# A change to a kernel

A Trainium2 kernel in Tile. Each change is traced through the code before it is run; then its result is given, and at the end why.

## The inputs

The reference program's inputs, by name, type and shape:

~~~text
x: float32 [3125, 128]
src: int32 [103125]
dst: int32 [103125]
edge_attr_4: float32 [103125, 4]
edge_weight: float32 [103125]
L0_gnn_W1: float32 [128, 128]
L0_gnn_as1: float32 [4, 32]
L0_gnn_ad1: float32 [4, 32]
L0_gnn_b1: float32 [128]
L0_gnn_W2: float32 [128, 128]
L0_gnn_as2: float32 [4, 32]
L0_gnn_ad2: float32 [4, 32]
L0_gnn_b2: float32 [128]
L0_gnn_W3: float32 [128, 512]
L0_gnn_as3: float32 [4, 128]
L0_gnn_ad3: float32 [4, 128]
L0_gnn_b3: float32 [128]
L1_gnn_w1: float32 [128, 512]
L1_gnn_b1: float32 [512]
L1_gnn_w2: float32 [512, 128]
L1_gnn_b2: float32 [128]
L1_gnn_gamma: float32 [128]
L1_gnn_beta: float32 [128]
L2_gnn_Wk: float32 [6, 128, 128]
L2_gnn_bk: float32 [6, 128]
L2_gnn_bias: float32 [128]
L3_gnn_W_edge: float32 [4, 128, 128]
L3_gnn_b_edge: float32 [4, 128]
L3_gnn_W_ih: float32 [384, 128]
L3_gnn_W_hh: float32 [384, 128]
L3_gnn_b_ih: float32 [384]
L3_gnn_b_hh: float32 [384]
~~~

## The kernel

This version passes the check below. Parts that the changes do not touch are left out, as marked.

~~~python
# ... lines 1 to 5 stand in the diff
from concourse import mybir
from concourse._compat import with_exitstack
F32 = mybir.dt.float32
BF16 = mybir.dt.bfloat16
F16 = mybir.dt.float16
F32R = mybir.dt.float32r
# ... lines 12 to 17 stand in the diff
PSUM = bass.MemoryType.PSUM
DRAM = bass.MemoryType.DRAM
N = 3125
E = 103125
P = 128
NT = 25
NP = NT * P
EP = 125
EC = E // P
ER = E - P * EC
CH = 275
NCH = E // CH
SL = 64
CW = 448
QB = 16
QG = 8
# ... lines 34 to 39 stand in the diff
    def at(self, step, fn):
        self.todo[max(step, self.now + 0.01)].append(fn)
    def stages(self, gen, step, gap=1):
        def go(t):
            if next(gen, self) is not self:
                self.at(t + gap, lambda: go(t + gap))
        self.at(step, lambda: go(step))
    def run(self, step):
        self.now = step
        for k in sorted(k for k in self.todo if k <= step):
            for fn in self.todo.pop(k):
                fn()
    def items(self, step):
        self.now = step
        return [fn for k in sorted(k for k in self.todo if k <= step) for fn in self.todo.pop(k)]
    def finish(self):
        while self.todo:
            self.run(min(self.todo))
class Gnn:
    def __init__(self, ctx, tc, ins, out, dbg=None):
        self.ctx, self.tc, self.nc, self.i, self.out = ctx, tc, tc.nc, ins, out
        self.dbg = dbg or {}
    def consts(self):
# ... lines 63 to 69 stand in the diff
        self.identb = cp.tile([P, P], BF16, name="identb")
        nc.vector.tensor_scalar(self.identb, jp, 0.0, None, op0=OP.is_equal)
        self.identr = cp.tile([P, P], F32R, name="identr")
        nc.vector.tensor_copy(self.identr, self.identf)
        jm = jp.bitcast(I32)[:, 0:32]
        nc.vector.tensor_scalar(jm, jm, 31, None, op0=OP.bitwise_and)
        self.quads = cp.tile([P, 32], F32, name="quads")
# ... lines 77 to 82 stand in the diff
        nc.gpsimd.iota(self.nid, pattern=[[P, NT]], base=0, channel_multiplier=1,
                       allow_small_or_imprecise_dtypes=True)
        self.iol = cp.tile([P, P], BF16, name="iol")
        nc.gpsimd.iota(self.iol, pattern=[[1, P]], base=1, channel_multiplier=0,
                       allow_small_or_imprecise_dtypes=True)
        self.ioa = cp.tile([P, 26], BF16, name="ioa")
        nc.gpsimd.iota(self.ioa, pattern=[[1, 26]], base=0, channel_multiplier=0,
                       allow_small_or_imprecise_dtypes=True)
        self.xT = cp.tile([P, NP], F32, name="xT")
        self.cnt = cp.tile([P, NT], F32, name="cnt")
        self.sw = cp.tile([P, NT], F32, name="sw")
    def by_lane(self, q, t, ap):
        w = [1] * (len(ap.shape) - 1)
        q.dma_start(t[:, 0:EC], ap[0:P * EC].rearrange("(p c) k -> p c k" if w else "(p c) -> p c", c=EC))
        q.dma_start(t[0:ER, EC:EC + 1], ap[P * EC:E].rearrange("(p c) k -> p c k" if w else "(p c) -> p c", c=1))
    def edges(self, ep, pp):
        nc, tc, i = self.nc, self.tc, self.i
        dp = self.dp
        self.rec = dp.tile([-(-(E + SL) // SL), SL, 4], F32, name="rec")
        recf = self.rec.rearrange("r s w -> (r s) w")
        self.AT = dp.tile([NC7, P, 7, NT, SL], U16, name="AT")
        V = nc.vector
        W = EC + 1
        self.k0 = self.cp.tile([P, NT], F32, name="k0")
        self.k0i = self.cp.tile([P, NT], I32, name="k0i")
        st = ep.tile([1, NCH], I32, name="st")
        nc.sync.dma_start(st, bass.AP(tensor=i["dst"].tensor, offset=i["dst"].offset, ap=[[0, 1], [CH, NCH]]))
# ... lines 110 to 130 left out
        def starts(t0, t1):
            scr = ep.tile([P, NCH], F32, name="scr")
            for t in range(t0, t1):
                V.tensor_scalar(scr, crow, self.nid[:, t:t + 1], 0.0, op0=OP.is_lt, op1=OP.add,
                                accum_out=kc[:, t:t + 1])
# ... lines 136 to 138 left out
        lo = ep.tile([P, W], I32, name="lo")
        V.tensor_scalar(lo, si, 127, None, op0=OP.bitwise_and)
        nc.scalar.activation(rb[:, :, 0], lo, AF.Copy, bias=1.0)
        hi = ep.tile([P, W], I32, name="hi")
        V.tensor_scalar(hi, si, 7, None, op0=OP.logical_shift_right)
# ... lines 144 to 156 left out
        V.tensor_tensor(sel, m01, m23, op=OP.is_ge)
        V.tensor_scalar(s1, s1, 15.0, 1.0, op0=OP.mult, op1=OP.add)
        V.tensor_scalar(s3, s3, 3840.0, 256.0, op0=OP.mult, op1=OP.add)
        V.tensor_tensor(s1, s1, sel, op=OP.mult)
        V.scalar_tensor_tensor(s3, sel, 0.5, s3, op0=OP.is_lt, op1=OP.mult)
# ... lines 162 to 169 left out
    def build_pools(self, ctx):
        tc = self.tc
        self.bp = ctx.enter_context(tc.tile_pool(name="build", bufs=2))
        self.bps = ctx.enter_context(tc.tile_pool(name="buildp", bufs=2, space=PSUM))
    def first(self, t):
        nc, V = self.nc, self.nc.vector
        rows = self.i["dst"].rearrange("(k c) -> k c", c=CH)
        g = self.bp.tile([P, CH], I32, name="g2", bufs=2)
        nc.gpsimd.indirect_dma_start(out=g, out_offset=None, in_=rows,
                                     in_offset=bass.IndirectOffsetOnAxis(ap=self.k0i[:, t:t + 1], axis=0))
        yield
        scr = self.bp.tile([P, CH], BF16, name="scr2")
# ... lines 182 to 187 left out
        nc.gpsimd.indirect_dma_start(out=self.ell[t], out_offset=None, in_=self.rec,
                                     in_offset=bass.IndirectOffsetOnAxis(ap=fi, axis=1))
    def keys(self, t):
        nc, V = self.nc, self.nc.vector
# ... lines 192 to 195 left out
        V.tensor_scalar(va, rf[:, :, 2], self.nid[:, t:t + 1], 0.0, op0=OP.is_equal, op1=OP.add,
                        accum_out=self.cnt[:, t:t + 1])
# ... lines 198 to 200 left out
        V.scalar_tensor_tensor(ws, rf[:, :, 3], 1.0, va, op0=OP.mult, op1=OP.mult,
                               accum_out=self.sw[:, t:t + 1])
# ... lines 203 to 211 left out
    def onehots(self, t, b0):
        V = self.nc.vector
        kk = self.kk[t]
        ks = slice(b0, b0 + QB)
# ... lines 216 to 236 left out
        ps = self.bps.tile([P, 2, 512], F32, name="bd", bufs=2)
# ... lines 238 to 284 left out
        nb = N // P
# ... lines 286 to 289 left out
        for t0 in range(0, NT, 4):
# ... lines 291 to 297 left out
        lo, hi = c * CW, c * CW + CS[c]
# ... lines 299 to 307 left out
        self.nc.scalar.dma_start(t, bass.AP(tensor=ap.tensor, offset=ap.offset, ap=[[0, P], [1, n]]))
# ... lines 309 to 323 left out
    def logit_weights(self, lp, wp):
        nc, V = self.nc, self.nc.vector
        self.W, self.wuv, self.uv = {}, {}, {}
        for L in (1, 2, 3):
# ... lines 328 to 333 left out
            for k, nm in enumerate(("as", "ad")):
# ... lines 335 to 337 left out
                V.tensor_reduce(self.wuv[L][:, 4 * k:4 * k + 4], tmp.rearrange("p (h c) -> p h c", h=4),
                                axis=AX.X, op=OP.add)
        self.level(self.W[3].rearrange("p (h c) -> p h c", h=4), 4, wp.tile([P, 4], F32, name="m3"))
    def level(self, w, n, m):
        V = self.nc.vector
        V.tensor_reduce(m, w, axis=AX.X, op=OP.add)
# ... lines 344 to 354 left out
    def halves(self, pool, src, name, bufs=1):
        V = self.nc.vector
        o = []
        hi = pool.tile(list(src.shape), I32, name=name + "h", bufs=bufs)
# ... lines 359 to 361 left out
        lo = pool.tile(list(src.shape), F32R, name=name + "l", bufs=bufs)
        V.tensor_tensor(lo, src, hi.bitcast(F32), op=OP.subtract)
        return hr, lo
    def logits(self, L, gp, pool_js):
        nc, V = self.nc, self.nc.vector
# ... lines 367 to 372 left out
        nc.tensor.matmul(pt, mm, self.identf, start=True, stop=True)
        m1 = gp.tile([8, 1], F32, name="m1")
        V.tensor_reduce(m1, pt, axis=AX.X, op=OP.max)
# ... lines 376 to 390 left out
        V.tensor_tensor(e, e, b(4), op=OP.min)
        V.tensor_tensor(e, e, b(0), op=OP.add)
# ... lines 393 to 397 left out
        V.tensor_tensor(d, d, b(8), op=OP.add)
# ... lines 399 to 410 left out
    def cast(self, pd, c, r, rows, h=0):
        m_ = rows.stop - rows.start
        for k, (o, l0, m) in enumerate(self.wins(c)):
# ... lines 414 to 417 left out
    def gat(self, L, h_, gp, pp, plan, pool_js, heads, chunk, nb, start, ahead=2, before=lambda: None):
        nc, V = self.nc, self.nc.vector
# ... lines 420 to 423 left out
        for k in range(2):
# ... lines 425 to 429 left out
            td.append(self.dp.tile([4, NP], F32, name=f"td{L}{k}"))
            nc.sync.dma_start(td[k].rearrange("h (t p) -> (h t) p", p=P), tr)
        xp = gp.tile([P, NT, 4, C], F32, name="xp")
        groups = [list(range(j0, min(j0 + 4, NT))) for j0 in range(0, NT, 4)]
        NG = len(groups)
        order = [(c, h) for c in range(NC7) for h in range(4)]
        es, tps, tss = {}, {}, {}
        def products(js):
            per = 512 // D
            for a in range(0, len(js), per):
                jj = js[a:a + per]
                k = len(jj)
                ps = self.bank()
# ... lines 443 to 447 left out
                if L == 3:
                    nc.scalar.activation(xp[:, jj[0], :, C - 1], pj[:, jj[0]], AF.Copy)
        def load(c, h):
            tss[c, h] = [gp.tile([P, CW], F32, name=f"ts{k}", bufs=1 + k) for k in range(2 if pool_js else 1)]
# ... lines 452 to 458 stand in the diff
                x, g = x + 1, g - NG
            if x < len(order):
                c, h = order[x]
                n = CS[c]
                for j in groups[g]:
                    if j in pool_js:
                        es[x, j] = e = gp.tile([P, CW], F32, name="wc", bufs=nb["e"])
# ... lines 466 to 468 left out
        rows(0, 0)
# ... lines 470 to 472 left out
        for k in range(-24, 0):
            plan.run(k)
        for g in range(nb["a"]):
            exps(0, g)
        start()
        for x, (c, h) in enumerate(order):
            n, lo = CS[c], c * CW
            tp = tps.pop((c, h))
            py = pp.tile([P, 512], F32, name="py", bufs=nb["y"])
# ... lines 482 to 527 left out
        nc, V = self.nc, self.nc.vector
# ... lines 529 to 544 left out
    def gat_small(self, L, h_, gp, pp, plan, pool_js, nb, start, *a):
        nc, V = self.nc, self.nc.vector
# ... lines 547 to 562 left out
        def tail(c):
            n, lo = CS[c], c * CW
            y4 = parts["y"]
            last = c == NC7 - 1
# ... lines 567 to 593 left out
    def gat_large(self, h_, x_, gp, sp, pp, plan, pool_js, nb, start):
        nc, V = self.nc, self.nc.vector
# ... lines 596 to 599 left out
        V.tensor_scalar(fill, self.identf, 0.25, None, op0=OP.mult)
        V.tensor_scalar(fill[:, P - 1:P], fill[:, P - 1:P], -0.25, None, op0=OP.add)
        def heads(c, h, py, S):
# ... lines 603 to 605 left out
            ys[c][1].append(sp.tile([P, CW], F32, name="ysb", bufs=6))
            nc.scalar.activation(ys[c][1][h][:, :n], py[:, :n], AF.Copy)
            nc.sync.dma_start(ys[c][0][:, h * n:h * n + n], ys[c][1][h][P - 1:P, :n])
        def tail(c):
            n, lo = CS[c], c * CW
# ... lines 611 to 613 left out
            last = c == NC7 - 1
            rd = None if last else (yield from self.recips(c, sd, sp))
            r = []
            def row(h):
                r.append(sp.tile([P, CW], F32, name="rb", bufs=2)[:, :n])
# ... lines 619 to 636 left out
            pz = self.bank()
# ... lines 638 to 646 left out
    def rstd(self, c, z, gp, nq=1):
        nc, V = self.nc, self.nc.vector
# ... lines 649 to 653 left out
        for k, (o, l0, m) in enumerate(self.wins(c)):
# ... lines 655 to 662 left out
        vh = self.halves(gp, v[:, 2], "vh", 4)
        yield
        pR = self.bank()
        self.cast(pR, c, vh, slice(0, P))
        return pR
    def norm(self, c, z, out, gp, nq):
        nc, V = self.nc, self.nc.vector
        n = CS[c]
        pm = self.bank()
        nc.tensor.matmul(pm[:, :n], self.mean1, z, start=True, stop=True)
        V.tensor_tensor(z, z, pm[:, :n], op=OP.subtract)
        yield
        pR = yield from self.rstd(c, z, gp, nq)
        V.tensor_tensor(out, z, pR[:, :n], op=OP.mult)
        yield
    def col(self, pool, ap, name, k=1):
# ... lines 679 to 684 stand in the diff
        si = lambda c, m: self.i["src"]
        mw = gp.tile([P, 13], F32, name="mw")
        pd = pp.tile([P, 512], F32, name="deg")
        sec = lambda ap, c, m: ap[0:P * EC].rearrange("(p c) -> p c", c=EC)[:, c:c + m]
        for k, c0 in enumerate(range(0, W, M)):
            m = min(M, W - c0)
            e = min(m, EC - c0)
            si = gp.tile([P, M], I32, name="si2")
            w = gp.tile([P, M], F32, name="w2")
            for t, nm in ((si, "src"), (w, "edge_weight")):
                ap = self.i[nm]
                if e < m:
                    nc.gpsimd.memset(t[:, e:m], 0)
                    nc.sync.dma_start(t[0:ER, e:m], ap[P * EC:E].rearrange("(p c) -> p c", c=1))
                nc.sync.dma_start(t[:, 0:e], ap[0:P * EC].rearrange("(p c) -> p c", c=EC)[:, c0:c0 + e])
            it = gp.tile([P, M], I32, name="it2")
# ... lines 701 to 704 left out
            V.tensor_scalar(it[:, :m], si[:, :m], 127, None, op0=OP.bitwise_and)
# ... lines 706 to 715 left out
            for b0 in range(0, m, B):
                ol = gp.tile([P, B, P], BF16, name="ol2")
                ks = slice(b0, b0 + B)
# ... lines 719 to 733 left out
        deg = gp.tile([P, NT], F32, name="degs")
        V.tensor_reduce(deg, pd[:, 0:3 * NT].rearrange("p (k a) -> p a k", k=3), axis=AX.X, op=OP.add)
        mx = gp.tile([P, 1], F32, name="mx")
        V.tensor_reduce(mx, deg, axis=AX.X, op=OP.max)
# ... lines 738 to 751 left out
        V.tensor_tensor(deg, deg, self.sw, op=OP.subtract)
        V.tensor_scalar(deg, deg, iv, None, op0=OP.mult)
        yield
        pt = self.bank()
        nc.tensor.matmul(pt[:NT, :P], deg, self.identf, start=True, stop=True)
        dt = gp.tile([NT, P], F32, name="degt")
        nc.scalar.activation(dt, pt[:NT, :P], AF.Copy)
        self.deg_d = self.dp.tile([1, NP], F32, name="deg_d")
        nc.sync.dma_start(self.deg_d[0].rearrange("(t p) -> t p", p=P), dt)
    def amax(self, gp):
        nc, V = self.nc, self.nc.vector
        ex = gp.tile([P, NC7 * NT], F32, name="ex")
        lim = gp.tile([P, 1], F32, name="lim")
        V.memset(lim, -15.0)
        for c in range(NC7):
            for j in range(NT):
                k = c * NT + j
                sc = gp.tile([P, CW], FP8, name="exs")
                nc.scalar.activation(sc[:, :CS[c]], self.A8[c][:, j, :CS[c]], AF.Relu, bias=lim, saturate=False,
# ... lines 771 to 777 stand in the diff
        xT = self.xT
# ... lines 779 to 788 stand in the diff
        w2 = lp.tile([P, 4, P], F32, name="w2")
        wab = lp.tile([P, 2, P], F32, name="wab")
        wh = lp.tile([P, 10, P], F32R, name="wh")
# ... lines 792 to 799 stand in the diff
        nc.sync.dma_start(wl[:, 0:4], i["L3_gnn_W_edge"].rearrange("t o d -> o t d"))
        nc.sync.dma_start(wl[:, 4:7], i["L3_gnn_W_ih"].rearrange("(g o) d -> o g d", o=P))
        nc.sync.dma_start(wl[:, 7:10], i["L3_gnn_W_hh"].rearrange("(g o) d -> o g d", o=P))
        nc.sync.dma_start(w1, i["L1_gnn_w1"].rearrange("d (k f) -> d k f", f=P))
        nc.sync.dma_start(w2, i["L1_gnn_w2"].rearrange("(k p) f -> p k f", p=P))
        nc.sync.dma_start(wk, i["L2_gnn_Wk"].rearrange("k p f -> p k f"))
        be = self.bcast(lp, i["L3_gnn_b_edge"], 512, "be3")
        b1 = self.col(lp, i["L1_gnn_b1"], "b1c", 4)
        b2 = self.col(lp, i["L1_gnn_b2"], "b2c")
        ga = self.col(lp, i["L1_gnn_gamma"], "gac")
        bt = self.col(lp, i["L1_gnn_beta"], "bec")
        bi = self.col(lp, i["L3_gnn_b_ih"], "bi", 3)
        bh = self.col(lp, i["L3_gnn_b_hh"], "bh", 3)
        bk = lp.tile([P, 7], F32, name="bk7")
        nc.scalar.dma_start(bk[:, 0:6], i["L2_gnn_bk"].rearrange("k p -> p k"))
        nc.scalar.dma_start(bk[:, 6:7], i["L2_gnn_bias"].rearrange("(p o) -> p o", o=1))
        bs = lp.tile([P, 1], F32, name="bs")
        brz = lp.tile([P, 2], F32, name="brz")
        s6 = lp.tile([P, 6], F32, name="ws6")
        def weights():
# ... lines 820 to 835 left out
            for a in (0, 4, 8):
                m = min(4, 10 - a)
                ps = self.bank()
                for q in range(m):
                    nc.tensor.transpose(ps[:, q * P:(q + 1) * P], wl[:, a + q], self.identf)
                act(wt[:, a:a + m], ps[:, :m * P].rearrange("p (k o) -> p k o", o=P), AF.Copy,
                    scale=TS if a == 0 else 1.0)
                yield
            mi = wm.bitcast(I32)
            V.tensor_scalar(mi, wt.bitcast(I32), -4096, None, op0=OP.bitwise_and)
            act(wh, wm, AF.Copy)
            V.tensor_tensor(wo, wt, wm, op=OP.subtract)
            yield
            V.tensor_scalar(be, be, TS, None, op0=OP.mult)
            V.tensor_tensor(wq, wl[:, 0:4], wl[:, 0:4], op=OP.mult)
            s4 = lp.tile([P, 4], F32, name="ws4")
            V.tensor_reduce(s4, wq, axis=AX.X, op=OP.add)
            V.tensor_reduce(self.bad[:, 4:5], s4, axis=AX.X, op=OP.max)
# ... lines 854 to 860 stand in the diff
            V.scalar_tensor_tensor(lx[:, 1, t0:t0 + m], ps[:, :m], 1024.0, lx[:, 0, t0:t0 + m],
                                   op0=OP.mult, op1=OP.subtract)
        def sums(c, pu, js):
            for j in js:
                for k in range(2):
                    nc.tensor.matmul(pu[:, :CS[c]], lx[:, k, j], self.A8[c][:, j, :CS[c]],
                                     start=(j == 0 and k == 0), stop=(j == NT - 1 and k == 1))
# ... lines 868 to 874 stand in the diff
            V.tensor_scalar(hi, h.bitcast(I32), -4096, None, op0=OP.bitwise_and)
            act(hhi[:, lo:lo + n], hi.bitcast(F32), AF.Copy)
            V.tensor_tensor(hlo[:, lo:lo + n], h, hi.bitcast(F32), op=OP.subtract)
            if c == NC7 - 1:
                for b in (hhi, hlo):
# ... lines 880 to 897 stand in the diff
            x = xT[:, lo:lo + n]
# ... lines 899 to 905 stand in the diff
                    ps = self.bank()
                    nc.tensor.matmul(ps[:, :n], w1[:, k], u[:, :n], start=True, stop=True)
                    hid.append(gp.tile([P, CW], F32, name="hid", bufs=2)[:, :n])
                    act(hid[k], ps[:, :n], AF.Relu, bias=b1[:, k:k + 1])
                if k:
                    nc.tensor.matmul(pz[:, :n], w2[:, k - 1], hid[k - 1], start=(k == 1), stop=(k == 4))
                yield
            z = gp.tile([P, CW], F32, name="z", bufs=2)[:, :n]
            V.scalar_tensor_tensor(z, pz[:, :n], b2, x, op0=OP.add, op1=OP.add)
            act(x, x, AF.Identity, bias=bt)
            sr = gp.tile([P, CW], F32, name="sr")
            nc.sync.dma_start(sr[:, :n], self.deg_d[0:1, lo:lo + n].to_broadcast([P, n]))
            pR = yield from self.rstd(c, z, gp, 2)
# ... lines 919 to 921 left out
            yield from self.norm(c, z, x, gp, 2)
            pb, pa = self.bank(), self.bank()
            nc.tensor.matmul(pb[:, :n], wab[:, 1], x, start=True, stop=True)
            V.tensor_tensor(z, pb[:, :n], sr[:, :n], op=OP.mult)
            nc.tensor.matmul(pa[:, :n], wab[:, 0], x, start=True, stop=True)
            V.tensor_tensor(z, z, pa[:, :n], op=OP.add)
            V.scalar_tensor_tensor(z, z, bs, x, op0=OP.add, op1=OP.add)
            yield
# ... lines 930 to 938 stand in the diff
        lanes(0)
        for t0 in range(0, full - 3, 4):
            if t0 + 8 <= full:
                step(lambda: lanes(t0 + 4))
            step(lambda: sums(0, pu, range(t0, t0 + 2)))
            step(lambda: sums(0, pu, range(t0 + 2, t0 + 4)))
        while plan.todo:
            step()
        small.close()
        gm = mid.enter_context(tc.tile_pool(name="mid", bufs=1))
        for t0 in range(t0 + 4, NT, 4):
            lanes(t0)
            step(lambda: sums(0, pu, range(t0, min(t0 + 4, NT))))
        plan.stages(dense(0, pu, gm), now[0])
        for c in range(1, NC7):
            pu = acc()
            for j0 in range(0, NT, 3):
                step(lambda: sums(c, pu, range(j0, min(j0 + 3, NT))))
            plan.stages(dense(c, pu, gm), now[0])
# ... lines 958 to 987 stand in the diff
            n, lo = CS[c], c * CW
            ai = gp.tile([P, CW], I32, name="hi")[:, :n]
            V.tensor_scalar(ai, pa.bitcast(I32)[:, :n], -4096, None, op0=OP.bitwise_and)
            ah = gp.tile([P, CW], F32R, name="ah")[:, :n]
            act(ah, ai.bitcast(F32), AF.Copy)
            al = gp.tile([P, CW], F32R, name="al")[:, :n]
            V.tensor_tensor(al, pa[:, :n], ai.bitcast(F32), op=OP.subtract)
            yield
            a_, h_ = (ah, al), (hhi[:, lo:lo + n], hlo[:, lo:lo + n])
            g = []
            for k in range(2):
                ps = self.bank()
                product(ps, 7 + k, h_, n, True, False)
                product(ps, 4 + k, a_, n, False, True)
                g.append(gp.tile([P, CW], F32, name=f"s{k}")[:, :n])
# ... lines 1003 to 1005 left out
            pn, pi = self.bank(), self.bank()
# ... lines 1007 to 1011 left out
            nn = gp.tile([P, CW], F32, name="nn")[:, :n]
            act(nn, r, AF.Tanh, bias=bi[:, 2:3])
            V.tensor_tensor(r, h_[0].bitcast(F32), nn, op=OP.subtract)
            V.tensor_tensor(r, r, h_[1].bitcast(F32), op=OP.add)
            yield
            V.tensor_tensor(r, r, z, op=OP.mult)
# ... lines 1018 to 1064 stand in the diff
        nc, V = self.nc, self.nc.vector
        f = gp.tile([P, 8], F32, name="vf")
        V.tensor_scalar(f[:, 0:3], self.bad[:, 1:4], 80.0, None, op0=OP.is_le)
        V.tensor_scalar(f[:, 3:4], self.bad[:, 4:5], 49.0, None, op0=OP.is_le)
        V.tensor_scalar(f[:, 4:5], self.bad[:, 5:6], 5000.0, None, op0=OP.is_le)
# ... lines 1070 to 1080 stand in the diff
    def general(self):
        nc, tc, V, i = self.nc, self.tc, self.nc.vector, self.i
        G = nc.gpsimd
        B = EP
        IO = bass.IndirectOffsetOnAxis
        with ExitStack() as cx:
            cp = cx.enter_context(tc.tile_pool(name="gc", bufs=1))
            wp = cx.enter_context(tc.tile_pool(name="gw", bufs=1))
            pp = cx.enter_context(tc.tile_pool(name="gps", bufs=1, space=PSUM))
            dp = cx.enter_context(tc.tile_pool(name="gd", bufs=1, space=DRAM))
            idn = cp.tile([P, P], F32, name="idn")
            nc.sync.dma_start(idn, self.ident_d)
            low = cp.tile([B, B], F32, name="low")
            jj = cp.tile([B, B], I32, name="jj")
            G.iota(jj, pattern=[[1, B]], base=0, channel_multiplier=-1)
            V.tensor_scalar(low, jj, 0.0, None, op0=OP.is_lt)
            spare = cp.tile([B, 1], F32, name="spare")
            G.iota(spare, pattern=[[0, 1]], base=N, channel_multiplier=1, allow_small_or_imprecise_dtypes=True)
            one = cp.tile([1, B], F32, name="one")
# ... lines 1100 to 1102 left out
            tab = dp.tile([N, 4 * P], F32, name="tab")
# ... lines 1104 to 1112 left out
            def pt(name):
                return pp.tile([P, 512], F32, name="gp_" + name)
            def rows(ap, iv, name, w=None):
# ... lines 1116 to 1134 left out
            def index(ap, iv, name):
                t = tl([B, 1], name, I32)
                nc.sync.dma_start(t, ap.rearrange("(e o) -> e o", o=1)[bass.ds(iv, B)])
                return t
            def take(ap, ix, w, name):
                t = tl([B, w], name)
                G.indirect_dma_start(out=t, out_offset=None, in_=ap, in_offset=IO(ap=ix, axis=0))
                return t
# ... lines 1143 to 1189 left out
            def gat(L, src_t, dst_t, res=None):
# ... lines 1191 to 1199 left out
                zz = cp.tile([B, 516], F32, name="gzz", bufs=1)
# ... lines 1201 to 1319 left out
            with edges() as iv:
# ... lines 1321 to 1323 left out
                for nm, s_ in (("src", sd[0]), ("dst", sd[1])):
                    ix = index(i[nm], iv, "si")
# ... lines 1326 to 1351 left out
            with nodes() as iv:
                x = rows(hd[0], iv, "h")
                xT = flip(x, "hT")
                s2 = tl([B, 1], "wt")
                V.tensor_tensor(s2, rows(sd[0], iv, "s0"), rows(sd[1], iv, "s1"), op=OP.subtract)
# ... lines 1357 to 1433 left out
def tile_gnn(ctx, tc, ins, out, dbg=None, stop=99):
# ... lines 1435 to 1439 left out
    def banks(pool, name, bufs):
        g.bank = lambda: pool.tile([P, 512], F32, name=name, bufs=bufs)
    pools = lambda cx, nm, side=None: (cx.enter_context(tc.tile_pool(name=nm, bufs=1, side=side)),
                                       cx.enter_context(tc.tile_pool(name=nm + "p", bufs=1, space=PSUM)))
    ca, cw = ExitStack(), ExitStack()
    wp = cw.enter_context(tc.tile_pool(name="gatw", bufs=1))
    with ExitStack() as c1:
        ep, pp = pools(c1, "edge", "right")
        g.edges(ep, pp)
        g.load_x(ep, pp)
        g.logit_weights(ep, wp)
        g.x_d = g.dp.tile([P, NP], F32, name="x_d")
        nc.sync.dma_start(g.x_d, g.xT)
    adj = ca.enter_context(tc.tile_pool(name="adj", bufs=1, side="right"))
    g.A8 = [adj.tile([P, NT, CW], FP8, name=f"A8{c}") for c in range(NC7)]
    with ExitStack() as c2:
        g.build_pools(c2)
        gp, pp = pools(c2, "gat1")
        g.bank = lambda: g.bps.tile([P, 2, 512], F32, name="bd", bufs=2)[:, 0]
        plan = Plan()
        g.logit_tiles(1, g.xT, 0, NT)
        with ExitStack() as cm:
            g.gat_small(1, g.xT, gp, pp, plan, [1, 4, 7, 10, 13, 16, 19, 22],
                        dict(y=1, s=1, w=12, e=5, a=2, d=-1), lambda: cm.enter_context(tc.manual_schedule()), 7,
                        lambda: g.build(plan, 4, 7.25))
    if "hA" in dbg:
        nc.sync.dma_start(dbg["hA"], g.xT)
    if stop >= 2:
        with ExitStack() as c2:
# ... lines 1469 to 1495 stand in the diff
            if "xT" in dbg:
                nc.sync.dma_start(dbg["xT"], g.xT)
        cm.close()
# ... lines 1499 to 1504 stand in the diff
        cw.close()
    if stop >= 7:
        fast = nc.values_load(flag, min_val=0, max_val=1)
        with tc.If(fast < 1):
# ... lines 1509 to 1513 left out
def kernel(**inputs):
    import numpy as _np
    import concourse.bacc as _bacc
    import concourse.tile as _tile
    from concourse import mybir as _mybir
    from concourse.bass_utils import run_bass_kernel_spmd as _run
# ... lines 1520 to 1530 left out
~~~

## The check

Each version is built for the chip and then run in the instruction-level simulator with its race detector on. The run must end, and the outputs must be finite and agree with the reference within bounds. A version can fail by a data race, a semaphore race, a deadlock, NaN or inf, wrong values, a read of memory that it has not written, or a refusal by the build. The simulator fills memory that was never written with NaN and refuses most reads of bytes that still belong to an earlier tile. Tile gives a tile its slot at its first write; tiles of one tag take their slots in the order in which the code first writes them, while other ready work may be reordered; a deadlock over slots is found when the kernel is built.

## Change 1, to the kernel above

~~~diff
--- before.py
+++ after.py
@@ -1,5 +1,5 @@
 import math
-from collections import defaultdict
+from collections import defaultdict, deque
 from contextlib import ExitStack
 import concourse.bass as bass
 import concourse.tile as tile
@@ -12,6 +12,7 @@
 FP8 = mybir.dt.float8e4
 I32 = mybir.dt.int32
 U16 = mybir.dt.uint16
+U8 = mybir.dt.uint8
 AF = mybir.ActivationFunctionType
 OP = mybir.AluOpType
 AX = mybir.AxisListType
@@ -34,6 +35,11 @@
 NC7 = 7
 NE = N + N % 2
 CS = [min(CW, NE - c * CW) for c in range(NC7)]
+ND = 5
+KG = 236
+E0 = E - KG * P
+SW = 72
+S0 = int(N - KG * P * N / E) - (SW - 8) // 2
 class Plan:
     def __init__(self):
         self.todo, self.now = defaultdict(list), -10 ** 6
@@ -63,7 +69,8 @@
         nc, tc = self.nc, self.tc
         self.dp = self.ctx.enter_context(tc.tile_pool(name="dram", bufs=1, space=DRAM))
         cp = self.cp = self.ctx.enter_context(tc.tile_pool(name="consts", bufs=1))
-        jp = cp.tile([P, P], I32, name="jp")
+        jc = ExitStack()
+        jp = jc.enter_context(tc.tile_pool(name="jp", bufs=1, side="right")).tile([P, P], I32, name="jp")
         nc.gpsimd.iota(jp, pattern=[[1, P]], base=0, channel_multiplier=-1)
         self.identf = cp.tile([P, P], F32, name="identf")
         nc.vector.tensor_scalar(self.identf, jp, 0.0, None, op0=OP.is_equal)
@@ -77,6 +84,7 @@
         nc.vector.tensor_scalar(self.quads, jm, 0.0, None, op0=OP.is_equal)
         self.ident_d = self.dp.tile([P, P], F32, name="ident_d")
         nc.sync.dma_start(self.ident_d, self.identf)
+        jc.close()
         self.onesf = cp.tile([P, P], F32, name="onesf")
         nc.vector.memset(self.onesf, 1.0)
         self.nid = cp.tile([P, NT], F32, name="nid")
@@ -452,7 +460,7 @@
             for k, t in enumerate(tss[c, h]):
                 nc.sync.dma_start(t[:, :CS[c]], td[k][h:h + 1, c * CW:c * CW + CS[c]].to_broadcast([P, CS[c]]))
         def rows(c, h):
-            tps[c, h] = pp.tile([P, 512], F32, name="tp", bufs=2)
+            tps[c, h] = nb.get("p", pp).tile([P, 512], F32, name="tp", bufs=2)
             nc.scalar.activation(tps[c, h][:, :CS[c]], tss[c, h][0][:, :CS[c]], AF.Copy)
         def exps(x, g):
             while g >= NG:
@@ -679,6 +687,39 @@
         t = pool.tile([P, k], F32, name=name)
         self.nc.scalar.dma_start(t, ap.rearrange("(k p) -> p k", p=P))
         return t
+    def index(self, gp):
+        nc, V = self.nc, self.nc.vector
+        KH, KB = KG // 2, -(-KG // 8)
+        self.idx = self.cp.tile([P, KG], I32, name="idx")
+        self.dk = self.cp.tile([P, KG], F32, name="dk")
+        lob = gp.tile([P, KB, 8], F32, name="lob")
+        nc.gpsimd.iota(lob, pattern=[[31, KB], [4, 8]], base=S0, channel_multiplier=0,
+                       allow_small_or_imprecise_dtypes=True)
+        er = gp.tile([KH, 2, P, 4], F32, name="er")
+        rows = self.rec.rearrange("r s w -> (r s) w")[E0:E].rearrange("(a k p) w -> k a (p w)", a=2, p=P)
+        for a in range(2):
+            nc.sync.dma_start(er[:, a].rearrange("k p w -> k (p w)"), rows[:, a])
+        yield
+        yield
+        eb = er.bitcast(BF16)
+        ix = gp.tile([KH, 2, P], F32, name="ix")
+        ty = gp.tile([KH, 2, P], F32, name="ty")
+        V.tensor_scalar(ix, eb[:, :, :, 0], 4.0, -4.0, op0=OP.mult, op1=OP.add)
+        V.scalar_tensor_tensor(ix, eb[:, :, :, 1], 512.0, ix, op0=OP.mult, op1=OP.add)
+        for v in (1.5, 20.0, 300.0):
+            V.tensor_scalar(ty, eb[:, :, :, 2], v, None, op0=OP.is_gt)
+            V.tensor_tensor(ix, ix, ty, op=OP.add)
+        V.tensor_copy(ty, er[:, :, :, 2])
+        yield
+        for x in (ix, ty):
+            ps = self.bank()
+            for a in range(2):
+                nc.tensor.transpose(ps[:, a * KH:a * KH + KH], x[:, a], self.identf[:KH, :KH])
+            if x is ix:
+                V.tensor_copy(self.idx, ps[:, 0:KG])
+            else:
+                V.tensor_tensor(self.dk, ps[:, 0:KG], lob.rearrange("p a b -> p (a b)")[:, 0:KG], op=OP.subtract)
+            yield
     def degrees(self, gp, pp):
         nc, V = self.nc, self.nc.vector
         B, W, M = 13, EC + 1, 65
@@ -771,7 +812,7 @@
                                      accum_out=ex[:, k:k + 1])
                 yield
         V.tensor_reduce(self.bad[:, 6:7], ex, axis=AX.X, op=OP.max)
-    def late(self, left, mid, adj, small, pp, plan, k0):
+    def late(self, left, mid, adj, small, pp, tps, tpp, plan, k0):
         nc, tc, V, i = self.nc, self.tc, self.nc.vector, self.i
         act = nc.scalar.activation
         TS = 512.0
@@ -779,10 +820,14 @@
         now = [k0]
         self.bank = lambda: pp.tile([P, 512], F32, name="bk", bufs=3)
         acc = lambda: pp.tile([P, 512], F32, name="py", bufs=2)
+        gates, moves = deque(), deque()
         def step(fn=lambda: None):
             fn()
             for f in plan.items(now[0]):
                 f()
+            for line in gates, moves:
+                if line and next(line[0], line) is line:
+                    line.popleft()
             now[0] += 1
         lp = left.enter_context(tc.tile_pool(name="late", bufs=1))
         w1 = lp.tile([P, 4, P], F32, name="w1")
@@ -792,8 +837,8 @@
         wo = lp.tile([P, 10, P], F32R, name="wo")
         hlo = lp.tile([P, NP], F32R, name="hlo")
         hhi = lp.tile([P, NP], F32R, name="hhi")
-        hl = [lp.tile([P, NT, 2, 512], F16, name="hl0")]
-        flat = hl[0].rearrange("p j k o -> p (j k o)")
+        hl = [lp.tile([P, NT, 4, 2, P], F16, name="hl0")]
+        flat = hl[0].rearrange("p j t k o -> p (j t k o)")
         cols = lambda a, m: flat.bitcast(F32)[:, a * P:(a + m) * P].rearrange("p (k o) -> p k o", o=P)
         wl, wk, wt, wm, wq = cols(0, 10), cols(10, 6), cols(16, 10), cols(26, 10), cols(36, 4)
         lx = flat[:, 18 * 1024:18 * 1024 + 2 * NT * P].rearrange("p (k t f) -> p k t f", k=2, t=NT)
@@ -854,7 +899,7 @@
             V.tensor_reduce(self.bad[:, 5:6], be, axis=AX.X, op=OP.max, apply_absolute_value=True)
         def lanes(t0):
             m = min(4, NT - t0)
-            ps = pp.tile([P, 4, P], F32, name="tp", bufs=2)
+            ps = tpp.tile([P, 4, P], F32, name="tp", bufs=2)
             for t in range(m):
                 nc.tensor.transpose(ps[:, t], xT[:, (t0 + t) * P:(t0 + t + 1) * P], self.identf)
             act(lx[:, 0, t0:t0 + m], ps[:, :m], AF.Copy, scale=1024.0)
@@ -868,7 +913,9 @@
         def product(ps, w, r, n, start, stop):
             for q, (a, b) in enumerate(((wh, 0), (wh, 1), (wo, 0))):
                 nc.tensor.matmul(ps[:, :n], a[:, w], r[b], start=start and q == 0, stop=stop and q == 2)
-        made = [0] * 5
+        made, kept = [set() for _ in range(5)], [set() for _ in range(5)]
+        tabs = [self.dp.tile([NP * 4, 2 * P], F16, name=f"tab{k}") for k in range(2)]
+        tp = [tpp, 2]
         def keep(c, h, gp):
             n, lo = CS[c], c * CW
             hi = gp.tile([P, CW], I32, name="hi")[:, :n]
@@ -880,18 +927,30 @@
                     act(b[:, NE:NP], b.bitcast(F32)[:, 0:NP - NE], AF.Copy)
         def trans(c, s, gp):
             d = hl[s % 2]
-            for t in range(c * CW // P, NT if c == NC7 - 1 else (c + 1) * CW // P):
-                ps = pp.tile([P, 512], F32, name="tp", bufs=2)
+            kept[s].add(c)
+            ct = lambda t: {t * P // CW, min(t * P + P - 1, NE - 1) // CW}
+            todo = None
+            for t in [t for t in range(NT) if c in ct(t) and ct(t) <= kept[s]]:
+                ps = tp[0].tile([P, 512], F32, name="tp", bufs=tp[1])
                 ts = slice(t * P, t * P + P)
                 for q, (a, b) in enumerate(((hhi, wh), (hhi, wo), (hlo, wh))):
                     nc.tensor.matmul(ps, a[:, ts], b[:, 0:4].rearrange("p t o -> p (t o)"),
                                      start=(q == 0), stop=(q == 2))
-                tb = gp.tile([P, 512], F32, name="tb")
-                V.tensor_tensor(tb, ps, be, op=OP.add)
-                act(d[:, t, 0], tb, AF.Copy)
+                tb = gp.tile([P, 4, P], F32, name="tb", bufs=2)
+                V.tensor_tensor(tb.rearrange("p t o -> p (t o)"), ps, be, op=OP.add)
+                act(d[:, t, :, 0], tb, AF.Copy)
+                if todo:
+                    todo()
+                def todo(t=t, ts=ts, tb=tb):
+                    V.tensor_tensor(d[:, t, :, 1], tb, d[:, t, :, 0], op=OP.subtract)
+                    nc.sync.dma_start(tabs[s % 2].rearrange("(n t) o -> n (t o)", t=4)[ts],
+                                      d[:, t].rearrange("p t k o -> p (t k o)"))
+                    made[s].add(t)
                 yield
-                V.tensor_tensor(d[:, t, 1], tb, d[:, t, 0], op=OP.subtract)
-                made[s] = t + 1
+            if todo:
+                todo()
+            if s == 0:
+                ended.append(c)
         ended = []
         def dense(c, pu, gp):
             n, lo = CS[c], c * CW
@@ -899,7 +958,7 @@
             u = gp.tile([P, CW], F32, name="u")
             V.scalar_tensor_tensor(u[:, :n], pu[:, :n], 1.0 / 1024, x, op0=OP.mult, op1=OP.subtract)
             yield
-            pz = pp.tile([P, 512], F32, name="deg")
+            pz = tpp.tile([P, 512], F32, name="deg")
             hid = []
             for k in range(5):
                 if k < 4:
@@ -930,9 +989,7 @@
             pR = yield from self.rstd(c, z, gp, 2)
             V.tensor_tensor(x, z, pR[:, :n], op=OP.mult)
             keep(c, x, gp)
-            yield
-            yield from trans(c, 0, gp)
-            ended.append(c)
+            moves.append(trans(c, 0, gp))
         plan.stages(weights(), now[0] + 1)
         pu = acc()
         full = (NC7 - 1) * CW // P
@@ -958,30 +1015,28 @@
         adj.close()
         right = small.enter_context(tc.tile_pool(name="gated", bufs=1, side="right"))
         JG = 5
-        runs = [(c, j0) for s in range(4) for c in range(NC7) for j0 in range(0, NT, JG)]
+        runs = [(c, j0) for s in range(4) for c in range(ND) for j0 in range(0, NT, JG)]
         ats, aks = {}, {}
         def load(q):
             if q < len(runs):
                 c, j0 = runs[q]
                 nh = -(-CS[c] // SL)
-                ats[q] = right.tile([P, 7, JG, SL], U16, name="at", bufs=3)
+                ats[q] = right.tile([P, 7, JG, SL], U16, name="at1", bufs=3)
                 nc.sync.dma_start(ats[q][:, :nh], self.AT[c, :, :nh, j0:j0 + JG, :])
         def split(q):
             if q < len(runs):
                 nh = -(-CS[runs[q][0]] // SL)
-                aks[q] = []
-                for k in range(2):
-                    ak = right.tile([P, 7, JG, SL], U16, name=f"at{k}", bufs=2)
-                    V.tensor_scalar(ak[:, :nh], ats[q][:, :nh], 4 * k, 0x0f0f, op0=OP.logical_shift_right,
-                                    op1=OP.bitwise_and)
-                    aks[q].append(ak.bitcast(FP8).rearrange("p h j (q b) -> p h j q b", b=2))
-                del ats[q]
+                at = ats.pop(q)
+                lo = right.tile([P, 7, JG, SL], U16, name="at0", bufs=2)
+                V.tensor_scalar(lo[:, :nh], at[:, :nh], 0x0f0f, None, op0=OP.bitwise_and)
+                V.tensor_scalar(at[:, :nh], at[:, :nh], 4, 0x0f0f, op0=OP.logical_shift_right, op1=OP.bitwise_and)
+                aks[q] = [a.bitcast(FP8).rearrange("p h j (q b) -> p h j q b", b=2) for a in (lo, at)]
         def typed(q, s, c, j, pa):
             nh = -(-CS[c] // SL)
             for t in range(4):
                 m = aks[q][t % 2][:, :nh, j % JG, :, t // 2]
                 for k in range(2):
-                    nc.tensor.matmul(pa[:, :nh * SL], hl[s % 2][:, j, k, t * P:(t + 1) * P], m,
+                    nc.tensor.matmul(pa[:, :nh * SL], hl[s % 2][:, j, t, k], m,
                                      start=(j == 0 and t == 0 and k == 0),
                                      stop=(j == NT - 1 and t == 3 and k == 1))
         def gated(s, c, pa, gp):
@@ -1018,47 +1073,101 @@
             V.tensor_tensor(r, r, nn, op=OP.add)
             if s < 3:
                 keep(c, r, gp)
-                yield
-                yield
                 while len(hl) < 2:
                     yield
-                yield from trans(c, s + 1, gp)
+                moves.append(trans(c, s + 1, gp))
             else:
                 V.tensor_tensor(r, r, xT[:, lo:lo + n], op=OP.add)
                 yield
                 yield from self.norm(c, r, z, gp, 2)
                 for o, l0, m in self.wins(c):
-                    ps = pp.tile([P, 512], F32, name="tp", bufs=2)
+                    ps = tp[0].tile([P, 512], F32, name="tp", bufs=tp[1])
                     nc.tensor.transpose(ps[:, :P], z[:, o:o + P], self.identf)
-                    ob = gp.tile([P, P], F32, name="o", bufs=3)
+                    ob = gp.tile([P, P], F32, name="o", bufs=2)
                     act(ob, ps[:, :P], AF.Copy)
                     m = min(m, N - (lo + o + l0))
                     nc.sync.dma_start(self.out[lo + o + l0:lo + o + l0 + m], ob[l0:l0 + m])
                     yield
+        idx, dk = self.idx, self.dk
+        self.hit = right.tile([P, KG], F32, name="hit")
+        iod = right.tile([P, SW], BF16, name="iod")
+        nc.gpsimd.iota(iod, pattern=[[1, SW]], base=0, channel_multiplier=0, allow_small_or_imprecise_dtypes=True)
+        zz = right.tile([P, P], F16, name="zz")
+        nc.gpsimd.memset(zz, 0.0)
+        spans = {}
+        for k in range(KG):
+            lo = S0 + 31 * (k // 8) + 4 * (k % 8)
+            if lo + SW > ND * CW and lo < NE:
+                spans[k] = max(lo, ND * CW), min(lo + SW, NE), lo
+        ks = sorted(spans)
+        last = {c: max(k for k in ks if spans[k][0] < (c + 1) * CW) for c in range(ND, NC7)}
+        queue = [(s, k) for s in range(4) for k in ks]
+        got, pgs, at = [], {}, [0, 0.0]
+        B = 8
+        def feed(rate):
+            at[1] += rate
+            while at[1] >= 1:
+                at[1] -= 1
+                more = at[0] < len(queue) and len(made[queue[at[0]][0]]) == NT and tp[1] == 1
+                if not more:
+                    at[1] = min(at[1], 1.0)
+                if got and (len(got) == B or not more):
+                    take(*got.pop(0))
+                if more:
+                    s, k = queue[at[0]]
+                    g = right.tile([P, 2, P], F16, name="g", bufs=B)
+                    nc.gpsimd.indirect_dma_start(
+                        out=g.rearrange("p k o -> p (k o)"), out_offset=None,
+                        in_=tabs[s % 2],
+                        in_offset=bass.IndirectOffsetOnAxis(ap=idx[:, k:k + 1], axis=0))
+                    got.append((s, k, g))
+                    at[0] += 1
+        def take(s, k, g):
+            lo, hi, l0 = spans[k]
+            oh = right.tile([P, SW], U8, name="oh", bufs=4)
+            V.tensor_scalar(oh[:, :hi - lo], iod[:, lo - l0:hi - l0], dk[:, k:k + 1], 0.0, op0=OP.is_equal,
+                            op1=OP.add, accum_out=self.hit[:, k:k + 1])
+            for c in range(lo // CW, (hi - 1) // CW + 1):
+                if (s, c) not in pgs:
+                    pg = pgs[s, c] = tp[0].tile([P, 512], F32, name="pg", bufs=2)
+                    nc.tensor.matmul(pg[:, :CS[c]], zz, hl[s % 2][:, 0].rearrange("p t k o -> p (t k o)")[:, 0:CS[c]],
+                                     start=True, stop=False, skip_group_check=True)
+                a, b = max(lo, c * CW), min(hi, c * CW + CS[c])
+                for q in range(2):
+                    nc.tensor.matmul(pgs[s, c][:, a - c * CW:b - c * CW], g[:, q], oh.bitcast(FP8)[:, a - lo:b - lo],
+                                     start=False, stop=(k == last[c] and q == 1), skip_group_check=True)
+                if k == last[c]:
+                    gates.append(gated(s, c, pgs.pop((s, c)), right))
+        RT = 2.0
         load(0)
         load(1)
         split(0)
         q = 0
         for s in range(4):
-            for c in range(NC7):
+            for c in range(ND):
                 pa = acc()
                 for j in range(NT):
                     if j % JG == 0:
                         load(q + 2)
                         split(q + 1)
-                    while made[s] <= j:
+                    while j not in made[s]:
                         step()
+                        feed(RT)
                     step(lambda: typed(q, s, c, j, pa))
+                    feed(RT)
                     if j % JG == JG - 1:
                         del aks[q]
                         q += 1
                     if len(hl) < 2 and len(ended) == NC7:
                         mid.close()
                         hl.append(mid.enter_context(tc.tile_pool(name="hl1p", bufs=1)).tile(
-                            [P, NT, 2, 512], F16, name="hl1"))
-                plan.stages(gated(s, c, pa, right), now[0])
-        while plan.todo:
+                            [P, NT, 4, 2, P], F16, name="hl1"))
+                        tps.close()
+                        tp[:] = [tps.enter_context(tc.tile_pool(name="gatedp", bufs=1, space=PSUM)), 1]
+                gates.append(gated(s, c, pa, right))
+        while plan.todo or gates or moves or got or at[0] < len(queue):
             step()
+            feed(RT)
         if "xT" in self.dbg:
             nc.sync.dma_start(self.dbg["xT"][:, 0:N], xT[:, 0:N])
     def verdict(self, gp):
@@ -1070,11 +1179,20 @@
         V.tensor_scalar(f[:, 5:6], self.bad[:, 6:7], 0.0, None, op0=OP.is_le)
         V.tensor_reduce(f[:, 6:7], f[:, 0:6], axis=AX.X, op=OP.add)
         V.tensor_reduce(f[:, 7:8], self.cnt, axis=AX.X, op=OP.add)
+        v = gp.tile([P, 2], F32, name="vh")
+        t0, p0 = -(-ND * CW // P), ND * CW % P
+        V.tensor_reduce(v[:, 0:1], self.hit, axis=AX.X, op=OP.add)
+        V.tensor_reduce(v[:, 1:2], self.cnt[:, t0:NT], axis=AX.X, op=OP.add)
+        V.tensor_tensor(v[:, 0:1], v[:, 1:2], v[:, 0:1], op=OP.subtract)
+        if p0:
+            V.tensor_tensor(v[p0:P, 0:1], v[p0:P, 0:1], self.cnt[p0:P, t0 - 1:t0], op=OP.add)
         ps = self.bank()
         nc.tensor.matmul(ps[:1, 0:2], self.onesf[:, 0:1], f[:, 6:8], start=True, stop=True)
+        nc.tensor.matmul(ps[:1, 2:3], self.onesf[:, 0:1], v[:, 0:1], start=True, stop=True)
         o = gp.tile([1, 2], F32, name="vo")
         V.tensor_scalar(o[:, 0:1], ps[:1, 0:1], 6.0 * P, None, op0=OP.is_equal)
         V.tensor_scalar(o[:, 1:2], ps[:1, 1:2], float(E), o[:, 0:1], op0=OP.is_equal, op1=OP.mult)
+        V.tensor_scalar(o[:, 1:2], ps[:1, 2:3], 0.0, o[:, 1:2], op0=OP.is_equal, op1=OP.mult)
         flag = self.cp.tile([1, 1], I32, name="flag")
         V.tensor_copy(flag, o[:, 1:2])
         return flag
@@ -1469,27 +1587,29 @@
             gp, pp = pools(c2, "gat2")
             banks(pp, "bk", 2)
             plan = Plan()
+            plan.stages(g.index(gp), 20, 2)
             with ExitStack() as cm:
                 g.gat_small(2, g.xT, gp, pp, plan, [1, 4, 7, 10, 13, 16, 19, 22],
                             dict(y=2, s=2, w=12, e=6, a=2, d=1), lambda: cm.enter_context(tc.manual_schedule()))
     if "hB" in dbg:
         nc.sync.dma_start(dbg["hB"], g.xT)
     if stop >= 3:
-        small, big, late, mid, cm = (ExitStack() for _ in range(5))
+        small, big, late, mid, cm, tps = (ExitStack() for _ in range(6))
         pp = late.enter_context(tc.tile_pool(name="lps", bufs=1, space=PSUM))
+        tpp = tps.enter_context(tc.tile_pool(name="lpt", bufs=1, space=PSUM))
         sp = small.enter_context(tc.tile_pool(name="g3s", bufs=1, side="right"))
         gp = big.enter_context(tc.tile_pool(name="g3b", bufs=1))
         scr = big.enter_context(tc.tile_pool(name="g3c", bufs=1, side="right"))
         banks(pp, "bk", 3)
         plan = Plan()
-        plan.stages(g.degrees(scr, pp), 2, 1.0)
+        plan.stages(g.degrees(scr, tpp), 2, 1.0)
         plan.stages(g.amax(scr), 4, 1)
-        k = g.gat_large(g.xT, g.x_d, gp, sp, pp, plan, [5, 11, 17, 23], dict(y=2, s=1, w=7, e=4, a=2, d=1),
+        k = g.gat_large(g.xT, g.x_d, gp, sp, pp, plan, [5, 11, 17, 23], dict(y=2, s=1, w=7, e=4, a=2, d=1, p=tpp),
                         lambda: cm.enter_context(tc.manual_schedule()))
         big.close()
         cw.close()
         if stop >= 6:
-            g.late(late, mid, ca, small, pp, plan, k)
+            g.late(late, mid, ca, small, pp, tps, tpp, plan, k)
             flag = g.verdict(g.cp)
         else:
             plan.finish()
@@ -1499,6 +1619,7 @@
         small.close()
         mid.close()
         ca.close()
+        tps.close()
         late.close()
     else:
         ca.close()
~~~

### Trace

1. Hunks in order.
- Imports, constants: `ND`=5, `KG`=236, `E0`=103125−30208=72917, `SW`=72, `S0`=2209−32=2177.
- `consts`: `jp` moves to a short right-side pool.
- `rows` in `gat`: "tp" may come from `nb["p"]`.
- `index`: gathers `rec[E0:E]`, makes `idx` and `dk` [128,236].
- `late`: deques `gates` and `moves`; `hl` becomes [P,NT,4,2,P]; DRAM `tabs`; `trans` by straddle sets; `pz` and "tp" from `tpp`.
- `split`: shifts in place. The typed path covers chunks 0–4; chunks 5 and 6 are gathered (`g`, `oh`, "pg", `zz`, `hit`).
- `verdict`: a count check on `hit`. Main: `tps`/`lpt` split from `lps`, closed and replaced by `gatedp`.

2. `jp`. Every read (`identf`, `identb`, `jm`, `quads`) stands before `jc.close()`, and the `ident_d` DMA reads `identf`, not `jp`. The next right-side pool is "edge", opened later, and Tile orders its writes after the release.

3. PSUM banks. `lps` has bk 3 and py 2; `lpt` has tp 2 and deg 1: 8 in all. After the swap `gatedp` has tp 1 and pg 2, so 5+3=8. `gatedp` sits above `lps`, and `tps.close()` precedes `late.close()`. Does any user of `tpp` outlive the swap? It needs `len(ended) == NC7`; `ended.append(c)` is the end of `trans(c, 0)`, after `dense` returned. Later users read `tp[0]`, which is replaced in place.

4. `index`. Column a*118+k, partition p is edge E0+(118a+k)*128+p, matching "(a k p) w". `er` is 4096 B per partition. `lo+1` gives 4(lo+1)−4; 512·hi completes 4·src. The types 1, 16, 256, 4096 against 1.5, 20, 300 give 0–3 (the factors 15,1 and 3840,256 are printed; their storage in bf16 slot 2, and hi in slot 1, is left out). Transposes take [118,128] with `identf[:118,:118]`, fp32 into fp32, in one bank of 944 bytes. `idx` peaks near 12499, exact in fp32. It starts at step 20 with gap 2 and ends about step 30; gat1's build spacing (21 tiles at 7.25) shows a run of well over 100 steps.

5. Window. `lob` for k=0 is 2177, for k=235 is 2177+29·31+12=3088. Edges per node are 33, so 128 edges move 3.88 nodes, against 31/8=3.875. The margin is about 32 nodes below and 36 above. Node 2240 begins near edge 73920, about 1000 above `E0`. Every k has lo+72>2240 and lo<3126, so all 236 columns of `hit` are written before `verdict` reads them. `spans[0]`=(2240,2249,2177), width 9; the last ends at 3126.

6. `trans`. Tile 3 (384–511) has `ct`={0,1}: chunk 0 emits tiles 0–2, chunk 1 emits 3–6. Tile 17 has {4,5}. Tile 24 has {6} by the min with NE−1. Each tile is emitted once, when its last chunk starts. `tb` has two slots: tile t writes, tile t+1 writes, then `todo(t)` reads the first, then t+2 takes it. This order cannot deadlock. The table row is 4n+t with (k o), matching `idx` and `g` [P,2,P].

7. Does `trans` overwrite `lx`, which begins at element 18·1024 of `hl0`, while `sums` of chunk 6 still reads it? Tile 18 belongs to chunk 5. `dense(5)` yields once after `u`, five times in the k loop, and further in two `rstd` and one `norm`, so at least a dozen steps; the nine steps of `sums(6)` are emitted first.

8. Table reuse. `tabs[s%2]` is rewritten by `trans(c, s+2)`, which needs some `gated(s+1, c)`. Its product needs every j in `made[s+1]`, hence `gated(s,5)` and `gated(s,6)`, the latter queued at `k == last[6]`=235. All gathers of s therefore precede the rewrite in program order, and Tile tracks the DRAM tiles. The same argument covers `hl[s%2][:, 0]` in the `zz` matmul and the hhi/hlo rewrites.

9. `feed`. At rate 2: with `more`, eight entries fill `got`; on the ninth, `take(*got.pop(0))` is emitted before the new `g`, so 8 slots suffice. Without `more`, the budget is capped at 1 and the loop ends (2→1→0) while `got` drains. For s=0 it starts once `tp[1] == 1`, after typed chunk 0. Could the build spin for ever? In `while j not in made[s]`, each trip calls `step` and `feed`, so gathers, gates and moves all advance.

10. Slots. "at1": runs q, q+1, q+2 live gives three; `load(q+3)` follows `typed` of q. "at0": q and q+1 give two. The in-place shift follows the `lo` read and uses identical addresses. "py": `gated(c)` is queued with 25 steps before the next chunk ends, and it reads `pa` at its start, ahead of `acc()` two chunks later. "pg": (s,5) and (s,6) fill two slots; (s+1,5) starts only after both were consumed.

11. Accumulation. The `zz` matmul with `start=True` covers `CS[c]` columns and sets their bits; later matmuls have `start=False` on subranges, so they add, as the Trainium skill's PSUM page states for has_written. `hl` tile 0 is already finite data, so zero times it is zero. Byte 1 read as fp8e4 is 2^-9, cancelled by `TS`=512, just as in the nibble path. fp16 against fp8 is the same operand mix as `typed`. `gated` reads `pa[:, :n]`, and 438 columns are set for chunk 6.

12. `accum_out` goes to fp32 `hit` while the main output is U8 in SBUF; `dk` is an fp32 [P,1] scalar. Nothing printed makes it illegal.

13. `verdict`: t0=18, p0=64; `cnt[:,18:25]` plus `cnt[64:128,17]` are nodes ≥2240. Both inputs start at partition 64. The second matmul with start clears bits, not data, per the same PSUM page, so `ps[:1,0:2]` survives. `hit` lives in `small`, closed after the verdict.

14. Space. Right side: two 4480-byte tiles are saved; g 4096, `tb` 2048, hit 944 and small items are added, about equal. `mid` gains 2 KiB and gat2 about 7 KiB; those totals cannot be formed.

15. No fault was followed to a failure. The riskiest new access is the gather from `tabs`; `len(made[...]) == NT` places it after every table write, and the `last` rule places it before the next rewrite. The residue is unseen space in the gat2 and mid pools, and left-out record lines. Forecast: it passes.

Verdict before the run: it passes the check (chance of passing: 75 in 100).

### Result

The version passed the check.

## Why change 1 passed

A near version deadlocked:

~~~text
DeadlockException: Deadlock detected!
Tile at1_33627 (needed by I-33628, InstDMACopy from kernel.py::1013) is waiting for a slot of tag 'at1' (without tag= or offset=, a tile's tag is its name) of pool 'gated' (bufs=3); all of that tag's slots are held by at1_33124, at1_33271, at1_33432.
Tile s0_33487 (needed by I-33488, InstActivation from kernel.py::1046) is waiting for a slot of tag 's0' (without tag= or offset=, a tile's tag is its name) of pool 'gated' (bufs=1); all of that tag's slots are held by s0_33291.
[cut]
~~~

From that version to this one (the hunks that bear on the fault; 10 others are left out):

~~~diff
--- before.py
+++ after.py
@@ -820,8 +821,12 @@
         self.bank = lambda: pp.tile([P, 512], F32, name="bk", bufs=3)
         acc = lambda: pp.tile([P, 512], F32, name="py", bufs=2)
+        gates, moves = deque(), deque()
         def step(fn=lambda: None):
             fn()
             for f in plan.items(now[0]):
                 f()
+            for line in gates, moves:
+                if line and next(line[0], line) is line:
+                    line.popleft()
             now[0] += 1
         lp = left.enter_context(tc.tile_pool(name="late", bufs=1))
@@ -1062,9 +1074,7 @@
             if s < 3:
                 keep(c, r, gp)
-                yield
-                yield
                 while len(hl) < 2:
                     yield
-                yield from trans(c, s + 1, gp)
+                moves.append(trans(c, s + 1, gp))
             else:
                 V.tensor_tensor(r, r, xT[:, lo:lo + n], op=OP.add)
@@ -1125,8 +1135,8 @@
                 a, b = max(lo, c * CW), min(hi, c * CW + CS[c])
                 for q in range(2):
-                    nc.tensor.matmul(pgs[s, c][:, a - c * CW:b - c * CW], g[:, q], oh[:, a - lo:b - lo],
+                    nc.tensor.matmul(pgs[s, c][:, a - c * CW:b - c * CW], g[:, q], oh.bitcast(FP8)[:, a - lo:b - lo],
                                      start=False, stop=(k == last[c] and q == 1), skip_group_check=True)
                 if k == last[c]:
-                    plan.stages(gated(s, c, pgs[s, c], right), now[0])
+                    gates.append(gated(s, c, pgs.pop((s, c)), right))
         RT = 2.0
         load(0)
@@ -1155,6 +1165,6 @@
                         tps.close()
                         tp[:] = [tps.enter_context(tc.tile_pool(name="gatedp", bufs=1, space=PSUM)), 1]
-                plan.stages(gated(s, c, pa, right), now[0])
-        while plan.todo or got or at[0] < len(queue):
+                gates.append(gated(s, c, pa, right))
+        while plan.todo or gates or moves or got or at[0] < len(queue):
             step()
             feed(RT)
~~~

The easiest place to break is `gated`. It keeps one-slot tiles such as `g.append(gp.tile([P, CW], F32, name=f"s{k}")[:, :n])` alive across yields, and now has two producers: the typed loop and `take`. One can queue `gated(s, 5)` or `gated(s, 6)` while another `gated` is unfinished.

The near version gave both to the plan: `plan.stages(gated(s, c, pgs[s, c], right), now[0])` and `plan.stages(gated(s, c, pa, right), now[0])`. The plan advances every live generator each step, so a second one can write `s0` before the first has issued its last use. The message fits: s0_33487, needed by an InstActivation, waits on s0_33291 in a one-slot tag. at1_33627 waits too, probably because the typed products that would free it are behind the same stall; the rest of the message is cut.

Here both use `gates.append(...)`, and `step` advances only `line[0]`, popping it when it ends. One `gated` therefore finishes before the next writes `s0`. `trans` left `gated` for its own line, `moves`, so waiting for it does not hold `gates`. The rule, that slots follow first-write order and a cycle is refused at build, is the check's. In the kernel before the change only the typed loop queued `gated`, with 25 product steps between.

On a chip. No chip run of this version is shown, and a pass in the simulator leaves that open.

The trace in hindsight. The outcome was reached without the deciding cause. Step 1 lists the deques `gates` and `moves`, and step 9 says only that they advance; no step asks whether two `gated` generators can interleave on the one-slot tag `s0`. Step 10 checks "at1", "at0", "py" and "pg" but not that tag. Its "py" argument also assumes `gated(c)` starts soon, while it may wait behind others in `gates`, and the full length of `gated` is left out. Step 15's choice of the `tabs` gather as riskiest is not where the near version broke. Steps 4 (record fields, run length) and 14 (pool totals) rested on left-out lines or guesses; the pass settles that the pools fit and the outputs agree in the simulator.

To carry over. When a change adds a second producer of generators that hold one-slot tiles across yields, check that something runs those generators one after another, or keeps their holds on each one-slot tag from overlapping; count every tag they keep alive, not only the tags the diff resizes.
